# A change to a kernel

A Trainium2 kernel in Tile. Each change is traced through the code before it is run; then its result is given, and at the end why.

## The inputs

The reference program's inputs, by name, type and shape:

~~~text
x: float32 [16, 256, 512]
cond_2048: float32 [16, 512]
L0_cond_Wq: float32 [256, 256]
L0_cond_Wo: float32 [256, 256]
L2_cond_W_ih: float32 [512, 1536]
L2_cond_W_hh: float32 [512, 1536]
L2_cond_b_ih: float32 [1536]
L2_cond_b_hh: float32 [1536]
L3_cond_Wq: float32 [256, 256]
L3_cond_Wk: float32 [256, 256]
L3_cond_Wv: float32 [256, 256]
L3_cond_b: float32 [1]
~~~

## The kernel

This version passes the check below. Parts that the changes do not touch are left out, as marked.

~~~python
from contextlib import ExitStack
import numpy as np
import concourse.bass as bass
import concourse.tile as tile
from concourse import mybir
from concourse._compat import with_exitstack
F32 = mybir.dt.float32
AF = mybir.ActivationFunctionType
ALU = mybir.AluOpType
AX = mybir.AxisListType
PSUM = bass.MemoryType.PSUM
P = 128
NEG = -1e30
# ... lines 14 to 19 stand in the diff
    cols, parts, at = {}, [], 0
    def put(name, a):
        nonlocal at
        full = np.zeros((P, a.shape[1]), np.float32)
        full[: a.shape[0]] = a
        cols[name] = (a.shape[0], at, a.shape[1])
        parts.append(full)
        at += a.shape[1]
    def sections(n, H, dk, R):
        J = P // R
        slot, sub = np.arange(P) % R, np.arange(P) // R
# ... lines 31 to 44 left out
        pack = np.zeros((P, H // J, 32), np.float32)
        back = np.zeros((P, H // J, P), np.float32)
# ... lines 47 to 50 left out
        put("back" + n, back.reshape(P, -1))
    put("ident", np.eye(P, dtype=np.float32))
    put("quarter", (np.arange(P)[:, None] // 32 == np.arange(4)[None, :]).astype(np.float32))
    sections("0", H0, DK0, R0)
    cols["late"] = at
    sections("3", H3, DK3, R3)
    selC = np.zeros((P, 2, P), np.float32)
    for gp in range(2):
        for r in range(P):
# ... lines 60 to 65 stand in the diff
            gsel[base + j, 32 * j : 32 * j + 32] = 1.0
# ... lines 67 to 72 stand in the diff
    nc = tc.nc
    KC = D // P
    NT = T // P
    cpool = ctx.enter_context(tc.tile_pool(name="cpool", bufs=1))
    late = cols["late"]
    C = {0: cpool.tile([P, late], F32, tag="consts", name="C")}
    nc.sync.dma_start(out=C[0], in_=consts[:, 0:late])
    def cst(name):
        rows, at, n = cols[name]
        return C[0][0:rows, at : at + n] if at < late else C[late][0:rows, at - late : at - late + n]
    ident = cst("ident")
    cond_sb = cpool.tile([B, T], F32, tag="cond", name="cond_sb")
    nc.sync.dma_start(out=cond_sb, in_=cond)
# ... lines 86 to 91 stand in the diff
    def load_rows(t, w):
        for f in range(NT):
            nc.sync.dma_start(out=t[:, f], in_=w[f * P : (f + 1) * P, :])
    def load_square(pool, w, name):
        t = pool.tile([P, KC, D], F32, tag=name, name=name)
        nc.sync.dma_start(out=t, in_=w.rearrange("(oc p) c -> p oc c", p=P))
        return t
    def transposed(psm, wnat, oc, kc, name):
        ps = psm.tile([P, T], F32, tag="psm", name=name)
        nc.tensor.transpose(ps[:, 0:P], wnat[:, oc, kc * P : (kc + 1) * P], ident)
        return ps
    def projection(psm, wnat, flat, padded, R, dk, name):
        if padded is not None:
            nc.vector.memset(padded, 0.0)
        for oc in range(KC):
            for kc in range(KC):
                ps = transposed(psm, wnat, oc, kc, f"{name}t{oc}{kc}")
                if flat is not None:
                    nc.scalar.copy(flat[:, kc, oc * P : (oc + 1) * P], ps[:, 0:P])
                if padded is not None:
                    nh = P // dk
                    dst = padded[:, kc, oc * nh * R : (oc + 1) * nh * R].rearrange("p (h r) -> p h r", r=R)
                    nc.vector.tensor_copy(dst[:, :, 0:dk], ps[:, 0:P].rearrange("p (h i) -> p h i", i=dk))
    ENG = {mybir.EngineType.PE, mybir.EngineType.DVE, mybir.EngineType.Activation, mybir.EngineType.Pool}
    LEAD = 5
    class Attention:
        def __init__(self, es, n, H, dk, R, n_tiles, n_small, homes=None):
            self.n, self.H, self.dk, self.R = n, H, dk, R
            self.J = P // R
            self.G = H // self.J
            self.NG = B * self.G
            self.work = es.enter_context(tc.tile_pool(name=f"work{n}", bufs=2))
            pS = es.enter_context(tc.tile_pool(name=f"pS{n}", bufs=1, space=PSUM))
            self.pS = [pS.tile([P, 2, T], F32, tag=f"pS{i}", name=f"pS{n}_{i}") for i in range(n_tiles)]
            self.at = 0
            self.pav = es.enter_context(tc.tile_pool(name=f"pav{n}", bufs=1, space=PSUM))
# ... lines 128 to 133 stand in the diff
                nc.gpsimd.memset(v, 0.0)
                nc.gpsimd.memset(v[:, :, :, dk : dk + 1], 1.0)
                self.V.append(v)
                m = hold.tile([P, NT * P], F32, tag=f"nm{i}", name=f"nm{n}_{i}") if homes is None else homes[2 + i]
                m = m.rearrange("p (c r) -> p c r", r=P)
                nc.gpsimd.memset(m, 0.0)
                self.NM.append(m)
            self.qa, self.ka, self.e, self.acc, self.avs, self.rec = ({} for _ in range(6))
            self.tasks = {}
        def put(self, beat, where, f):
            self.tasks.setdefault((beat, where), []).append(f)
        def small(self, name):
            return self.psm.tile([P, T], F32, tag="psm", name=f"{name}_{self.n}")
        def scores(self):
            t = self.pS[self.at % len(self.pS)]
            self.at += 1
            return t
        def mask_rows(self, b):
            rows = self.work.tile([2, T], F32, tag="rows", name=f"rows{self.n}_{b}", bufs=1)
            nc.sync.dma_start(out=rows[0:1, :], in_=cond[b : b + 1, :])
            nc.sync.dma_start(out=rows[1:2, :], in_=onem[b : b + 1, :])
            return rows
# ... lines 156 to 162 stand in the diff
            v = self.V[b % 2]
            ps = self.small(f"pv_{b}_{half}").rearrange("p (c d) -> p c d", d=D)
            for c in range(2):
                tcn = 2 * half + c
                for kc in range(KC):
                    nc.tensor.matmul(ps[:, c], lhsT=xs[:, kc, tcn * P : (tcn + 1) * P], rhs=wT[:, kc, :],
                                     start=(kc == 0), stop=(kc == KC - 1))
            for c in range(2):
                nc.scalar.copy(v[:, 2 * half + c, :, 0 : self.dk], ps[:, c].rearrange("p (h i) -> p h i", i=self.dk))
        def project(self, b, g, xs, w, name):
            ps = self.small(f"p{name}_{b}_{g}")
            for kc in range(KC):
                nc.tensor.matmul(ps, lhsT=w[:, kc, g * P : (g + 1) * P], rhs=xs[:, kc, :],
                                 start=(kc == 0), stop=(kc == KC - 1))
            return ps
        def q_tile(self, G):
            self.qa[G] = self.work.tile([P, T], F32, tag="qa", name=f"qa{self.n}_{G}", bufs=3)
            return self.qa[G]
        def k_tile(self, G):
            self.ka[G] = self.work.tile([P, T], F32, tag="ka", name=f"ka{self.n}_{G}", bufs=3)
            return self.ka[G]
# ... lines 184 to 214 left out
        def weigh(self, n):
            G, kc = divmod(n, NT)
            b, g = divmod(G, self.G)
            R = self.R
            if kc == 0:
                self.acc[G] = self.pav.tile([P, T], F32, tag="pav", name=f"pav{self.n}_{G}")
            for j in range(self.J):
                nc.tensor.matmul(self.acc[G][R * j : R * j + R, :], lhsT=self.V[b % 2][:, kc, g * self.J + j, :],
                                 rhs=self.e[n][:, j, :], start=(kc == 0), stop=(kc == NT - 1))
            if kc == NT - 1:
                self.avs[G] = self.work.tile([P, T], F32, tag="avs", name=f"avs{self.n}_{G}", bufs=self.G + 3)
                nc.scalar.copy(self.avs[G], self.acc[G])
# ... lines 227 to 239 left out
        def normalize(self, b, g):
            G = b * self.G + g
            ps = self.small(f"back_{G}")
            back = cst("back" + self.n).rearrange("p (g c) -> p g c", c=P)
            nc.tensor.matmul(ps, lhsT=back[:, g], rhs=self.rec[b].rearrange("p q c -> p (q c)"), start=True, stop=True)
            pbs = self.work.tile([P, T], F32, tag="pbs", name=f"pbs{self.n}_{G}", bufs=2)
            nc.scalar.copy(pbs, ps)
            nc.gpsimd.tensor_tensor(self.avs[G], self.avs[G], pbs, ALU.mult)
# ... lines 248 to 274 left out
        src, acc = xp[b // 2 % 2], xT[:, j, b : b + 2, t0:t1]
# ... lines 276 to 279 left out
    with ExitStack() as es:
# ... lines 281 to 290 left out
        with tc.tile_pool(name="setup0", bufs=1) as sp, tc.tile_pool(name="psetup0", bufs=2, space=PSUM) as pss:
            wnat = load_square(sp, Wq0, "wq0nat")
# ... lines 293 to 295 left out
            for dc in range(KC):
                nc.sync.dma_start(out=wonat[:, dc, :, 0:DK0], in_=wo_v[dc])
            xs = {b: load_x(b) for b in range(3)}
            projection(pss, wnat, wqT, wqP, R0, DK0, "wq0")
            for dc in range(KC):
                flat = wonat[:, dc].rearrange("p h r -> p (h r)")
                for g in range(G0):
# ... lines 303 to 314 stand in the diff
        def masks0(b):
            rows = at.mask_rows(b)
            mk = at.mask_k(b, rows, cst("selK0"))
            ps = at.small(f"pmq_{b}")
            nc.tensor.matmul(ps, lhsT=cst("selQ0"), rhs=rows, start=True, stop=True)
            mq = at.work.tile([P, T], F32, tag="mq", name=f"mq_{b}", bufs=1)
            nc.scalar.copy(mq, ps)
            masks[b] = (mk, mq)
        def project0(b, g):
            mk, mq = masks[b]
            ps = at.project(b, g, xs[b], wqP, "q")
            G = b * at.G + g
# ... lines 327 to 341 left out
        for b in range(B):
# ... lines 343 to 353 left out
            for j in range(NT):
                at.put(o + 23 + 2 * j, "end", lambda b=b, j=j: finish0(b, j))
            if b % 2 and b < B - 1:
                for i in range(NT * TAPS // 2):
                    j, k = divmod(2 * i, TAPS)
                    at.put(o + 24 + 2 * j + i, "end", lambda b=b, j=j, k=k: conv(j, b - 1, (k, k + 1), 0, D))
        with tc.manual_schedule(engines=ENG):
            at.run()
# ... lines 362 to 374 stand in the diff
        gp = es.enter_context(tc.tile_pool(name="gru", bufs=2))
        gw = es.enter_context(tc.tile_pool(name="gruw", bufs=1))
        psg = es.enter_context(tc.tile_pool(name="psg", bufs=1, space=PSUM))
        psw = es.enter_context(tc.tile_pool(name="psw", bufs=2, space=PSUM))
        whh = gw.tile([P, NT, 3 * T], F32, tag="whh", name="whh")
# ... lines 380 to 384 left out
        for at_row, col, src, g in ((0, 0, bi, GATE_R), (4, 0, bh, GATE_R), (0, 1, bi, GATE_N), (36, 0, bh, GATE_N),
                                    (64, 0, bi, GATE_Z), (68, 0, bh, GATE_Z)):
# ... lines 387 to 391 left out
        def state(t):
            slot = hist[t // WIN % 2][:, t % WIN]
# ... lines 394 to 436 left out
        def step(t):
# ... lines 438 to 453 left out
            omzT = gp.tile([P, P], F32, tag="omzT", name=f"omzT_{t}")
            nc.vector.transpose(omzT, omz)
            def mine(tl):
                return tl.rearrange("p (f r) -> p f r", r=2 * B)[:, :, B * (t % 2) : B * (t % 2) + B]
            nn = gp.tile([P, NT, B], F32, tag="nn", name=f"nn_{t}")
            nc.scalar.activation(nn, mine(preT), AF.Tanh)
            d = gp.tile([P, NT, B], F32, tag="d", name=f"d_{t}")
            nc.vector.tensor_tensor(d, nn, before, ALU.subtract)
# ... lines 462 to 467 stand in the diff
        windows = {}
        with tc.manual_schedule(engines=ENG):
            for w in range(2):
                windows[w] = take_window(w * WIN)
            for half in input_parts(0):
                for f in half:
                    f()
            for t in range(D):
                if t % 2 == 0:
                    ahead = input_parts(t // 2 + 1) if t + 2 < D else ([], [])
# ... lines 478 to 480 left out
                for j, k, t0, t1 in rest[4 * t : 4 * t + 4]:
                    conv(j, B - 2, (k,), t0, t1)
                if t % WIN == 0 and t:
                    add_window(nc.gpsimd, t - WIN)
# ... lines 485 to 539 stand in the diff
    import concourse.bacc as _bacc
    from concourse.bass_utils import run_bass_kernel_spmd as _run
    nc = _bacc.Bacc("TRN2", target_bir_lowering=False, num_devices=1)
    consts, cols = host_constants()
    arrays, args = {}, []
    for name in _INS:
        a = np.ascontiguousarray(inputs[name])
        arrays[f"in_{name}_dram"] = a
        args.append(nc.dram_tensor(f"in_{name}_dram", a.shape, mybir.dt.from_np(a.dtype), kind="ExternalInput").ap())
    arrays["in_consts_dram"] = consts
    args.append(nc.dram_tensor("in_consts_dram", consts.shape, F32, kind="ExternalInput").ap())
# ... lines 551 to 555 left out
~~~

## The check

Each version is built for the chip and then run in the instruction-level simulator with its race detector on. The run must end, and the outputs must be finite and agree with the reference within bounds. A version can fail by a data race, a semaphore race, a deadlock, NaN or inf, wrong values, a read of memory that it has not written, or a refusal by the build. The simulator fills memory that was never written with NaN and refuses most reads of bytes that still belong to an earlier tile. Tile gives a tile its slot at its first write; tiles of one tag take their slots in the order in which the code first writes them, while other ready work may be reordered; a deadlock over slots is found when the kernel is built.

## Change 1, to the kernel above

~~~diff
--- before.py
+++ after.py
@@ -14,6 +14,7 @@
 B, D, T = 16, 256, 512
 H0, DK0, R0 = 8, 32, 64
 H3, DK3, R3 = 16, 16, 32
+ROOM = 320
 TAPS = 16
 XPAD = 16
 def host_constants():
@@ -60,6 +61,27 @@
             if r % R3 < DK3:
                 selC[r, gp, 64 * gp + DK3 * (r // R3) + r % R3] = 1.0
     put("selC", selC.reshape(P, 2 * P))
+    slot, sub = np.arange(P) % R3, np.arange(P) // R3
+    extra = [DK3, 0]
+    pack = np.zeros((P, 4, 32), np.float32)
+    back = np.zeros((P, 4, P), np.float32)
+    for g in range(4):
+        e = extra[g % 2]
+        pack[:, g] = (slot == e)[:, None] & ((4 * g + sub)[:, None] == np.arange(32)[None, :] % H3)
+        mine = (slot // DK3 == g % 2)
+        back[:, g] = (np.arange(P)[:, None] % 32 == (4 * g + sub)[None, :]) & mine[None, :]
+    put("packC", pack.reshape(P, -1))
+    put("backC", back.reshape(P, -1))
+    for q in range(2):
+        e, mine = extra[q], (slot // DK3 == q)
+        put(f"slotC{q}", (sub % 2 == q).astype(np.float32)[:, None])
+        put(f"headC{q}", mine.astype(np.float32)[:, None])
+        put(f"scaleC{q}", (np.float32(0.25) * mine).astype(np.float32)[:, None])
+        put(f"oneC{q}", (slot == e).astype(np.float32)[:, None])
+        put(f"maxC{q}", (slot == e + 1).astype(np.float32)[:, None])
+    put("iota", np.broadcast_to(np.arange(ROOM, dtype=np.float32), (P, ROOM)))
+    put("upto", np.triu(np.ones((P, P), np.float32)))
+    put("ones", np.ones((P, P), np.float32))
     gsel = np.zeros((P, P), np.float32)
     for base in (0, 32, 64):
         for j in range(4):
@@ -67,6 +89,89 @@
             gsel[base + 4 + j, 32 * j : 32 * j + 32] = 1.0
     put("gsel", gsel)
     return np.concatenate(parts, axis=1), cols
+class Slot:
+    i = None
+    def __init__(self):
+        self.enders = []
+class Slots:
+    def __init__(self, n):
+        self.free_at = {i: 0.0 for i in range(n)}
+    def new(self):
+        return Slot()
+    def take(self, slot):
+        return self, slot
+    def free(self, slot, *nodes):
+        slot.enders = list(nodes)
+        for n in nodes:
+            n.frees.append((self, slot))
+class Node:
+    def __init__(self, engine, dur, prio, deps, takes, emit, mode):
+        self.engine, self.dur, self.prio, self.deps, self.takes, self.emit, self.mode = engine, dur, prio, deps, takes, emit, mode
+        self.frees, self.users, self.end = [], [], None
+class Plan:
+    HOP, SLACK, SWITCH, STAY = 0.15, 0.12, 0.2, 0.25
+    def __init__(self):
+        self.nodes = []
+    def slots(self, n):
+        return Slots(n)
+    def add(self, engine, dur, prio, after, emit, mode=None):
+        deps = [x for x in after if isinstance(x, Node)]
+        node = Node(engine, dur, prio, deps, [x for x in after if not isinstance(x, Node)], emit, mode)
+        self.nodes.append(node)
+        return node
+    def order(self):
+        for n in self.nodes:
+            n.left = len(n.deps)
+            for d in n.deps:
+                d.users.append(n)
+        ready = [n for n in self.nodes if not n.left]
+        at, out, mode = {}, [], None
+        def wish(n):
+            return n.prio - self.STAY if n.engine == "PE" and n.mode == mode else n.prio
+        def begin(n):
+            t = 0.0 if n.engine == "SP" else at.get(n.engine, 0.0)
+            for d in n.deps:
+                t = max(t, d.end + (0.04 if d.engine == n.engine else self.HOP))
+            need = {}
+            for res, _ in n.takes:
+                need[res] = need.get(res, 0) + 1
+            for res, k in need.items():
+                free = sorted(res.free_at.values())
+                if len(free) < k:
+                    return None
+                t = max(t, free[k - 1])
+            return t
+        while ready:
+            starts = [(t, n) for n in ready if (t := begin(n)) is not None]
+            assert starts, "no instruction can go on"
+            first = min(t for t, _ in starts)
+            best = {}
+            for t, n in starts:
+                if t <= first + self.SLACK and (n.engine not in best or wish(n) < wish(best[n.engine][1])):
+                    best[n.engine] = (t, n)
+            t, n = min(best.values(), key=lambda x: x[0])
+            for res, slot in n.takes:
+                slot.i = min(res.free_at, key=lambda i: (res.free_at[i], i))
+                del res.free_at[slot.i]
+            n.end = t + n.dur
+            if n.engine == "PE":
+                n.end += self.SWITCH if n.mode != mode else 0.0
+                mode = n.mode
+            at[n.engine] = n.end
+            for res, slot in n.frees:
+                if all(e.end is not None for e in slot.enders):
+                    res.free_at[slot.i] = max(e.end for e in slot.enders) + self.HOP
+            ready.remove(n)
+            for u in n.users:
+                u.left -= 1
+                if not u.left:
+                    ready.append(u)
+            out.append(n)
+        assert len(out) == len(self.nodes)
+        return out
+    def run(self):
+        for n in self.order():
+            n.emit()
 @with_exitstack
 def tile_kernel(ctx: ExitStack, tc: tile.TileContext, x, cond, Wq0, Wo0, W_ih, W_hh, b_ih, b_hh,
                 Wq3, Wk3, Wv3, b3, consts, out, cols):
@@ -86,6 +191,8 @@
     onem = cpool.tile([B, T], F32, tag="onem", name="onem")
     nc.vector.tensor_scalar(onem, cond_sb, -1.0, 1.0, ALU.mult, ALU.add)
     condT = cpool.tile([P, NT, B], F32, tag="condT", name="condT")
+    posT = cpool.tile([P, NT, B], F32, tag="posT", name="posT")
+    flag = cpool.tile([1, 1], mybir.dt.int32, tag="flag", name="flag")
     xT = cpool.tile([P, NT, B, D], F32, tag="xT", name="xT")
     xp = [cpool.tile([P, NT, 2, XPAD + D], F32, tag=f"xp{i}", name=f"xp{i}") for i in range(2)]
     wih = cpool.tile([P, NT, 3 * T], F32, tag="wih", name="wih")
@@ -128,6 +235,7 @@
             self.psm = es.enter_context(tc.tile_pool(name=f"psm{n}", bufs=n_small, space=PSUM))
             hold = es.enter_context(tc.tile_pool(name=f"hold{n}", bufs=1))
             self.V, self.NM = [], []
+            self.home_mk = homes[4] if homes else None
             for i in range(2):
                 v = hold.tile([P, NT * H * R], F32, tag=f"v{i}", name=f"v{n}_{i}") if homes is None else homes[i]
                 v = v.rearrange("p (c h r) -> p c h r", c=NT, r=R)
@@ -156,7 +264,7 @@
         def mask_k(self, b, rows, selK):
             ps = self.small(f"pmk_{b}")
             nc.tensor.matmul(ps, lhsT=selK, rhs=rows, start=True, stop=True)
-            mk = self.work.tile([P, T], F32, tag="mk", name=f"mk{self.n}_{b}", bufs=1)
+            mk = self.home_mk if self.home_mk is not None else self.work.tile([P, T], F32, tag="mk", name=f"mk{self.n}_{b}", bufs=1)
             nc.scalar.activation(mk, ps, AF.Identity, bias=cst("row2" + self.n))
             return mk
         def values(self, b, half, xs, wT):
@@ -303,12 +411,31 @@
                     ps = pss.tile([P, T], F32, tag="psm", name=f"wo0t{dc}{g}")
                     nc.tensor.transpose(ps[:, 0:P], flat[:, g * P : (g + 1) * P], ident)
                     nc.vector.tensor_copy(woP[:, g, dc * P : (dc + 1) * P], ps[:, 0:P])
+            binary = sp.tile([B, T], F32, tag="binary", name="binary")
+            ones16 = sp.tile([B, 1], F32, tag="ones16", name="ones16")
+            count = sp.tile([B, 1], F32, tag="count", name="count")
+            good = sp.tile([B, 3], F32, tag="good", name="good")
+            nc.vector.memset(ones16, 1.0)
+            nc.vector.tensor_scalar(binary, cond_sb, 0.0, None, ALU.is_equal)
+            nc.vector.scalar_tensor_tensor(binary, cond_sb, 1.0, binary, ALU.is_equal, ALU.add)
+            nc.vector.tensor_reduce(good[:, 0:1], binary, AX.X, ALU.add)
+            nc.vector.tensor_reduce(count, cond_sb, AX.X, ALU.add)
+            nc.vector.tensor_scalar(good[:, 0:1], good[:, 0:1], float(T), None, ALU.is_equal)
+            nc.vector.tensor_scalar(good[:, 1:2], count, 1.0, None, ALU.is_ge)
+            nc.vector.tensor_scalar(good[:, 2:3], count, float(ROOM), None, ALU.is_le)
+            nc.vector.tensor_tensor(good[:, 0:1], good[:, 0:1], good[:, 1:2], ALU.mult)
+            nc.vector.tensor_tensor(good[:, 0:1], good[:, 0:1], good[:, 2:3], ALU.mult)
+            ps = pss.tile([P, T], F32, tag="psm", name="pgood")
+            nc.tensor.matmul(ps[0:1, 0:1], lhsT=good[:, 0:1], rhs=ones16, start=True, stop=True)
+            nc.vector.tensor_scalar(good[0:1, 1:2], ps[0:1, 0:1], float(B), None, ALU.is_equal)
+            nc.vector.tensor_copy(flag, good[0:1, 1:2])
             for j in range(NT):
                 ps = pss.tile([P, T], F32, tag="psm", name=f"condT{j}")
                 nc.tensor.transpose(ps[:, 0:B], cond_sb[:, j * P : (j + 1) * P], ident[0:B, 0:B])
                 nc.vector.tensor_copy(condT[:, j, :], ps[:, 0:B])
             for t in xp:
                 nc.gpsimd.memset(t[:, :, :, 0:XPAD], 0.0)
+        together = nc.values_load(flag[0:1, 0:1], min_val=0, max_val=1)
         at = Attention(es, "0", H0, DK0, R0, 2, 3)
         load_rows(wih, W_ih)
         masks = {}
@@ -362,13 +489,15 @@
     w3 = ctx.enter_context(tc.tile_pool(name="w3", bufs=1))
     C[late] = w3.tile([P, consts.shape[1] - late], F32, tag="consts3", name="C3")
     nc.sync.dma_start(out=C[late], in_=consts[:, late:])
-    wq3P = w3.tile([P, KC, H3 * R3], F32, tag="wq3P", name="wq3P")
-    wk3P = w3.tile([P, KC, H3 * R3], F32, tag="wk3P", name="wk3P")
+    wq3T = w3.tile([P, KC, D], F32, tag="wq3T", name="wq3T")
+    wk3T = w3.tile([P, KC, D], F32, tag="wk3T", name="wk3T")
     wv3T = w3.tile([P, KC, D], F32, tag="wv3T", name="wv3T")
-    selK3 = w3.tile([2, P], F32, tag="selK3", name="selK3")
-    b3_sb = w3.tile([2, 1], F32, tag="b3", name="b3_sb")
-    nc.sync.dma_start(out=b3_sb, in_=b3.rearrange("(o n) -> o n", o=1).broadcast_to([2, 1]))
-    nc.vector.scalar_tensor_tensor(selK3, cst("selA3"), b3_sb, cst("selK3"), ALU.mult, ALU.add)
+    b3_sb = w3.tile([P, 1], F32, tag="b3", name="b3_sb")
+    nc.sync.dma_start(out=b3_sb, in_=b3.rearrange("(o n) -> o n", o=1).broadcast_to([P, 1]))
+    top = w3.tile([P, 2], F32, tag="top", name="top")
+    for q in range(2):
+        nc.vector.scalar_tensor_tensor(top[:, q : q + 1], cst(f"oneC{q}"), b3_sb, cst(f"maxC{q}"), ALU.mult, ALU.add)
+    keysT = w3.tile([P, B], F32, tag="keysT", name="keysT")
     WIN = 16
     GATE_R, GATE_Z, GATE_N = 0, 1, 2
     with ExitStack() as es:
@@ -462,6 +591,19 @@
             m = gp.tile([P, NT, B], F32, tag="m", name=f"m_{t}")
             nc.vector.tensor_tensor(m, d, mine(omzT), ALU.mult)
             nc.vector.tensor_tensor(after, m, before, ALU.add)
+        def places():
+            ps = psw.tile([P, T], F32, tag="psm", name="places")
+            for f in range(NT):
+                for f2 in range(f + 1):
+                    nc.tensor.matmul(ps[:, f * B : (f + 1) * B], lhsT=cst("upto" if f2 == f else "ones"),
+                                     rhs=condT[:, f2, :], start=(f2 == 0), stop=(f2 == f))
+            flat = posT.rearrange("p f b -> p (f b)")
+            nc.vector.tensor_tensor(flat, ps[:, 0 : NT * B], condT.rearrange("p f b -> p (f b)"), ALU.mult)
+            nc.vector.tensor_scalar(flat, flat, -1.0, None, ALU.add)
+            for f in range(NT):
+                nc.tensor.matmul(ps[:, NT * B : NT * B + B], lhsT=cst("ones"), rhs=condT[:, f, :],
+                                 start=(f == 0), stop=(f == NT - 1))
+            nc.vector.tensor_copy(keysT, ps[:, NT * B : NT * B + B])
         wnats = [load_square(gw, w, n + "nat") for w, n in ((Wq3, "wq3"), (Wk3, "wk3"), (Wv3, "wv3"))]
         rest = [(j, k, t0, t1) for t0, t1 in ((TAIL, 64), (64, 128), (128, 192), (192, 256))
                 for j in range(NT) for k in range(TAPS)]
@@ -485,55 +627,333 @@
                     if t + WIN < D:
                         windows[t // WIN + 1] = take_window(t + WIN)
                 if t == 8:
-                    for wnat, padded, name in zip(wnats, (wq3P, wk3P, None), ("wq3", "wk3", "wv3")):
-                        projection(psw, wnat, wv3T if padded is None else None, padded, R3, DK3, name)
+                    for wnat, flat, name in zip(wnats, (wq3T, wk3T, wv3T), ("wq3", "wk3", "wv3")):
+                        projection(psw, wnat, flat, None, R3, DK3, name)
+                    places()
             add_window(nc.vector, D - WIN)
-    with ExitStack() as es:
-        homes = [t.rearrange("p a b c -> p (a b c)")[:, 0 : NT * H3 * R3] for t in xp]
-        homes += [wih[:, i, 0 : NT * P] for i in range(2)]
-        at3 = Attention(es, "3", H3, DK3, R3, 3, 1, homes)
-        xs3, mks = {}, {}
-        def turn3(b, kc):
-            if kc == 0:
-                xs3[b] = at3.work.tile([P, KC, T], F32, tag="x3", name=f"x3_{b}", bufs=3)
-            ps = at3.small(f"px3_{b}_{kc}")
-            for j in range(NT):
-                nc.tensor.transpose(ps[:, j * P : (j + 1) * P], xT[:, j, b, kc * P : (kc + 1) * P], ident)
-            nc.vector.tensor_copy(xs3[b][:, kc, :], ps)
-        def masks3(b):
-            mks[b] = at3.mask_k(b, at3.mask_rows(b), selK3)
-        def query3(b, g):
-            ps = at3.project(b, g, xs3[b], wq3P, "q")
-            nc.scalar.activation(at3.q_tile(b * at3.G + g), ps, AF.Identity, bias=cst("row13"), scale=0.25)
-        def key3(b, g):
-            ps = at3.project(b, g, xs3[b], wk3P, "k")
-            nc.vector.scalar_tensor_tensor(at3.k_tile(b * at3.G + g), ps, cst("rows3"), mks[b], ALU.add, ALU.mult)
-        selC = cst("selC")
-        def finish3(b, half):
-            ps = at3.small(f"po3_{b}_{half}")
-            for q in range(2):
-                nc.tensor.matmul(ps, lhsT=selC[:, q * P : (q + 1) * P], rhs=at3.avs[b * at3.G + 2 * half + q],
-                                 start=(q == 0), stop=(q == 1))
-            o = at3.work.tile([P, T], F32, tag="o", name=f"o_{b}_{half}")
-            nc.vector.tensor_tensor(o, xs3[b][:, half, :], ps, ALU.add)
-            nc.sync.dma_start(out=out[b, half * P : (half + 1) * P, :], in_=o)
-        for b in range(B):
-            o = 16 * b
-            at3.put(o - 13, "end", lambda b=b: turn3(b, 0))
-            at3.put(o - 9, "end", lambda b=b: turn3(b, 1))
-            at3.put(o - 8, "late", lambda b=b: masks3(b))
-            for g in range(at3.G):
-                at3.put(o + 4 * g - 7, "end", lambda b=b, g=g: query3(b, g))
-                at3.put(o + 4 * g - 6, "end", lambda b=b, g=g: key3(b, g))
-            at3.put(o - 5, "end", lambda b=b: at3.values(b, 0, xs3[b], wv3T))
-            at3.put(o - 1, "end", lambda b=b: at3.values(b, 1, xs3[b], wv3T))
-            at3.put(o + 16, "end", lambda b=b: at3.invert(b))
-            for g in range(at3.G):
-                at3.put(o + (18, 20, 21, 22)[g], "late", lambda b=b, g=g: at3.normalize(b, g))
-            at3.put(o + 26, "late", lambda b=b: finish3(b, 0))
-            at3.put(o + 28, "late", lambda b=b: finish3(b, 1))
-        with tc.manual_schedule(engines=ENG):
-            at3.run()
+    def attend_all():
+        with ExitStack() as es:
+            homes = [t.rearrange("p a b c -> p (a b c)")[:, 0 : NT * H3 * R3] for t in xp]
+            homes += [wih[:, i, 0 : NT * P] for i in range(2)] + [wih[:, 0, NT * P : NT * P + T]]
+            at3 = Attention(es, "3", H3, DK3, R3, 3, 1, homes)
+            xs3, mks = {}, {}
+            wq3P = wih[:, 2, 0 : KC * H3 * R3].rearrange("p (c n) -> p c n", c=KC)
+            wk3P = wih[:, 3, 0 : KC * H3 * R3].rearrange("p (c n) -> p c n", c=KC)
+            selK3 = at3.work.tile([2, P], F32, tag="selK3", name="selK3", bufs=1)
+            nc.vector.scalar_tensor_tensor(selK3, cst("selA3"), b3_sb[0:2], cst("selK3"), ALU.mult, ALU.add)
+            for flat, padded in ((wq3T, wq3P), (wk3T, wk3P)):
+                nc.vector.memset(padded, 0.0)
+                for kc in range(KC):
+                    nc.vector.tensor_copy(padded[:, kc].rearrange("p (h r) -> p h r", r=R3)[:, :, 0:DK3],
+                                          flat[:, kc].rearrange("p (h i) -> p h i", i=DK3))
+            def turn3(b, kc):
+                if kc == 0:
+                    xs3[b] = at3.work.tile([P, KC, T], F32, tag="x3", name=f"x3_{b}", bufs=3)
+                ps = at3.small(f"px3_{b}_{kc}")
+                for j in range(NT):
+                    nc.tensor.transpose(ps[:, j * P : (j + 1) * P], xT[:, j, b, kc * P : (kc + 1) * P], ident)
+                nc.vector.tensor_copy(xs3[b][:, kc, :], ps)
+            def masks3(b):
+                mks[b] = at3.mask_k(b, at3.mask_rows(b), selK3)
+            def query3(b, g):
+                ps = at3.project(b, g, xs3[b], wq3P, "q")
+                nc.scalar.activation(at3.q_tile(b * at3.G + g), ps, AF.Identity, bias=cst("row13"), scale=0.25)
+            def key3(b, g):
+                ps = at3.project(b, g, xs3[b], wk3P, "k")
+                nc.vector.scalar_tensor_tensor(at3.k_tile(b * at3.G + g), ps, cst("rows3"), mks[b], ALU.add, ALU.mult)
+            selC = cst("selC")
+            def finish3(b, half):
+                ps = at3.small(f"po3_{b}_{half}")
+                for q in range(2):
+                    nc.tensor.matmul(ps, lhsT=selC[:, q * P : (q + 1) * P], rhs=at3.avs[b * at3.G + 2 * half + q],
+                                     start=(q == 0), stop=(q == 1))
+                o = at3.work.tile([P, T], F32, tag="o", name=f"o_{b}_{half}")
+                nc.vector.tensor_tensor(o, xs3[b][:, half, :], ps, ALU.add)
+                nc.sync.dma_start(out=out[b, half * P : (half + 1) * P, :], in_=o)
+            for b in range(B):
+                o = 16 * b
+                at3.put(o - 13, "end", lambda b=b: turn3(b, 0))
+                at3.put(o - 9, "end", lambda b=b: turn3(b, 1))
+                at3.put(o - 8, "late", lambda b=b: masks3(b))
+                for g in range(at3.G):
+                    at3.put(o + 4 * g - 7, "end", lambda b=b, g=g: query3(b, g))
+                    at3.put(o + 4 * g - 6, "end", lambda b=b, g=g: key3(b, g))
+                at3.put(o - 5, "end", lambda b=b: at3.values(b, 0, xs3[b], wv3T))
+                at3.put(o - 1, "end", lambda b=b: at3.values(b, 1, xs3[b], wv3T))
+                at3.put(o + 16, "end", lambda b=b: at3.invert(b))
+                for g in range(at3.G):
+                    at3.put(o + (18, 20, 21, 22)[g], "late", lambda b=b, g=g: at3.normalize(b, g))
+                at3.put(o + 26, "late", lambda b=b: finish3(b, 0))
+                at3.put(o + 28, "late", lambda b=b: finish3(b, 1))
+            with tc.manual_schedule(engines=ENG):
+                at3.run()
+    def attend_together():
+        with ExitStack() as es:
+            work = es.enter_context(tc.tile_pool(name="workC", bufs=1))
+            pp = es.enter_context(tc.tile_pool(name="psumC", bufs=1, space=PSUM))
+            plan, LEADS = Plan(), 1.8
+            def tiles(name, n, shape, space=work):
+                return plan.slots(n), [space.tile(shape, F32, tag=f"{name}{i}", name=f"{name}C{i}") for i in range(n)]
+            NK, G, TAILK = 3, H3 * R3 // P, ROOM - 2 * P
+            V = [t.rearrange("p a b c -> p (a b c)")[:, 0 : NK * H3 * R3].rearrange("p (c h r) -> p c h r", c=NK, r=R3) for t in xp]
+            V3 = [t[:, 2].rearrange("p (m q s) r -> p m q s r", m=2, q=2) for t in V]
+            E = [wih.rearrange("p a b -> p (a b)")[:, i * 4 * T : (i + 1) * 4 * T].rearrange("p (j t) -> p j t", t=T) for i in range(3)]
+            vs, es_ = plan.slots(2), plan.slots(3)
+            qs, Q = tiles("q", 4, [P, T])
+            ks, K = tiles("k", 4, [P, ROOM + P])
+            ms, NM = [plan.slots(1) for _ in range(2)], [work.tile([P, NT, P], F32, tag=f"nm{i}", name=f"nmC{i}") for i in range(2)]
+            NT3 = [work.tile([P, NT, 4], F32, tag=f"nt{i}", name=f"ntC{i}") for i in range(2)]
+            as_, A = tiles("a", 7, [P, T])
+            x3s, X3 = tiles("x3", 3, [P, KC, T])
+            xks, XK = tiles("xk", 2, [P, KC, 3 * P])
+            gs, GA = tiles("ga", 2, [P, NT, ROOM])
+            us, UB = plan.slots(2), [t.rearrange("p a b c -> p (a b c)")[:, NK * H3 * R3 : NK * H3 * R3 + ROOM] for t in xp]
+            mks, MK = tiles("mk", 2, [P, 2, ROOM])
+            ds, PB = tiles("pb", 2, [P, T])
+            rs, RE = tiles("re", 1, [P, P])
+            rrs, RR = tiles("rr", 1, [P, 4, P])
+            os_, O = tiles("o", 2, [P, T])
+            pairs, S = tiles("s", 3, [P, 2, T], pp)
+            banks, SM = tiles("sm", 1, [P, T], pp)
+            accs, AV = tiles("av", 1, [P, T], pp)
+            for i in range(2):
+                nc.gpsimd.memset(V[i], 0.0)
+                for q, e in ((0, DK3), (1, 0)):
+                    nc.gpsimd.memset(V[i][:, 0:2, q::2, e : e + 1], 1.0)
+                    for odd in range(2):
+                        nc.gpsimd.memset(V3[i][64 * odd : 64 * odd + 64, :, q, odd::2, e : e + 1], 1.0)
+                nc.gpsimd.memset(NM[i], 0.0)
+            def gather(b, g0):
+                ub, mk, ga, xk, x3, v = us.new(), mks.new(), gs.new(), xks.new(), x3s.new(), vs.new()
+                n = plan.add("DVE", 0.4, g0 - 4, [us.take(ub)], lambda: nc.vector.tensor_scalar(
+                    UB[ub.i], cst("iota"), keysT[:, b : b + 1], NEG, ALU.is_ge, ALU.mult))
+                for q in range(2):
+                    n = plan.add("DVE", 0.4, g0 - 4, [n] + ([mks.take(mk)] if q == 0 else []), lambda q=q: nc.vector.tensor_scalar(
+                        MK[mk.i][:, q], UB[ub.i], cst(f"oneC{q}"), top[:, q : q + 1], ALU.mult, ALU.add))
+                us.free(ub, n)
+                made = n
+                for f in range(NT):
+                    n = plan.add("DVE", 0.4, g0 - 5, [gs.take(ga)] if f == 0 else [n], lambda f=f: nc.vector.tensor_scalar(
+                        GA[ga.i][:, f], cst("iota"), posT[:, f, b : b + 1], None, ALU.is_equal))
+                moved, turned = [], []
+                for kc in range(KC):
+                    sm = banks.new()
+                    def product(kc=kc, sm=sm):
+                        for f in range(NT):
+                            nc.tensor.matmul(SM[sm.i][:, 0:ROOM], lhsT=xT[:, f, b, kc * P : (kc + 1) * P], rhs=GA[ga.i][:, f],
+                                             start=(f == 0), stop=(f == NT - 1))
+                    m = plan.add("PE", 2.15, g0 - 4.2 + 0.2 * kc, [n, banks.take(sm)] + ([xks.take(xk)] if kc == 0 else moved), product)
+                    c = plan.add("ACT", 0.5, g0 - 4.2, [m],
+                                 lambda kc=kc, sm=sm: nc.scalar.copy(XK[xk.i][:, kc, 0:ROOM], SM[sm.i][:, 0:ROOM]))
+                    c = plan.add("ACT", 0.3, g0 - 4.2, [c],
+                                 lambda kc=kc, sm=sm: nc.scalar.copy(XK[xk.i][:, kc, ROOM:], SM[sm.i][:, 2 * P : ROOM]))
+                    banks.free(sm, c)
+                    moved.append(c)
+                gs.free(ga, m)
+                for kc in range(KC):
+                    sm = banks.new()
+                    def turn(kc=kc, sm=sm):
+                        for j in range(NT):
+                            nc.tensor.transpose(SM[sm.i][:, j * P : (j + 1) * P], xT[:, j, b, kc * P : (kc + 1) * P], ident)
+                    m = plan.add("PE", 0.45, g0 - 3.6 + 0.2 * kc, [banks.take(sm)] + ([x3s.take(x3)] if kc == 0 else turned), turn)
+                    c = plan.add("DVE", 0.7, g0 - 3.6, [m], lambda kc=kc, sm=sm: nc.vector.tensor_copy(X3[x3.i][:, kc], SM[sm.i]))
+                    banks.free(sm, c)
+                    turned.append(c)
+                v_done = []
+                for c0 in range(0, NK, 2):
+                    sm = banks.new()
+                    some = range(c0, min(c0 + 2, NK))
+                    def values(some=some, sm=sm, c0=c0):
+                        for c in some:
+                            for kc in range(KC):
+                                nc.tensor.matmul(SM[sm.i][:, (c - c0) * D : (c - c0 + 1) * D],
+                                                 lhsT=XK[xk.i][:, kc, c * P : c * P + P], rhs=wv3T[:, kc],
+                                                 start=(kc == 0), stop=(kc == KC - 1))
+                    m = plan.add("PE", 0.86 * len(some), g0 - 1.6 + 0.2 * c0, moved + v_done + [banks.take(sm)] + ([] if c0 else [vs.take(v)]), values)
+                    for c in some:
+                        def spread(c=c, sm=sm, c0=c0):
+                            src = SM[sm.i][:, (c - c0) * D : (c - c0 + 1) * D]
+                            if c < 2:
+                                dst = V[v.i][:, c].rearrange("p (h q) r -> p h (q r)", q=2).rearrange("p h (m i) -> p h m i", i=DK3)
+                                nc.scalar.copy(dst[:, :, 0::3], src.rearrange("p (h m i) -> p h m i", m=2, i=DK3))
+                                return
+                            src = src.rearrange("p (m s q i) -> p m s q i", m=2, q=2, i=DK3)
+                            for q in range(2):
+                                for odd in range(2):
+                                    r = slice(64 * odd, 64 * odd + 64)
+                                    nc.scalar.copy(V3[v.i][r, :, q, odd::2, DK3 * q : DK3 * q + DK3], src[r, :, odd::2, q])
+                        m2 = plan.add("ACT", 0.4 if c < 2 else 1.0, g0 - 1.6, [m], spread)
+                        v_done.append(m2)
+                    banks.free(sm, m2)
+                return mk, xk, x3, v, moved, turned, v_done, made, m
+            def heads(b, hp, g0, mk, xk, x3, moved, turned, made):
+                gp, done = g0 + 2 * hp, [[], []]
+                qt, kt = [qs.new() for _ in range(2)], [ks.new() for _ in range(2)]
+                for w, x_, X_, deps, name, n, dur in ((wq3T, x3, X3, turned, "q", T, 1.72), (wk3T, xk, XK, moved + [made], "k", ROOM, 1.1)):
+                    sm = banks.new()
+                    def product(w=w, x_=x_, X_=X_, n=n, sm=sm):
+                        for kc in range(KC):
+                            nc.tensor.matmul(SM[sm.i][:, 0:n], lhsT=w[:, kc, hp * P : (hp + 1) * P], rhs=X_[x_.i][:, kc, 0:n],
+                                             start=(kc == 0), stop=(kc == KC - 1))
+                    m = plan.add("PE", dur, gp - 2.6 + 0.1 * (name == "k"), deps + [banks.take(sm)] + [(qs if name == "q" else ks).take(x) for x in (qt if name == "q" else kt)], product)
+                    for q in range(2):
+                        if name == "q":
+                            c = plan.add("ACT", 0.7, gp - 2.6, [m], lambda q=q, sm=sm: nc.scalar.activation(
+                                Q[qt[q].i], SM[sm.i], AF.Identity, bias=cst(f"oneC{q}"), scale=cst(f"scaleC{q}")))
+                        else:
+                            c = plan.add("DVE", 0.6, gp - 2.5, [m], lambda q=q, sm=sm: nc.vector.scalar_tensor_tensor(
+                                K[kt[q].i][:, 0:ROOM], SM[sm.i][:, 0:ROOM], cst(f"headC{q}"), MK[mk.i][:, q], ALU.mult, ALU.add))
+                        done[q].append(c)
+                    banks.free(sm, c)
+                last = c
+                for q in range(2):
+                    def diagonal(q=q):
+                        k = K[kt[q].i]
+                        for odd in range(2):
+                            nc.vector.tensor_scalar(k[:, ROOM + 64 * odd : ROOM + 64 * odd + 64], k[:, 2 * P : ROOM],
+                                                    cst(f"slotC{odd}"), None, ALU.mult)
+                    done[q].append(plan.add("DVE", 0.35, gp - 2.4, [done[q][-1]], diagonal))
+                return qt, kt, done, m, last
+            def group(g, b, gn, qt, kt, ready, v, v_done):
+                q, R, J = g % 2, R3, P // R3
+                nm, e_at = ms[q].new(), [DK3, 0][q]
+                maxed, first = [], []
+                for part in range(3):
+                    st = [pairs.new() for _ in range(2 if part < 2 else 1)]
+                    def scores(part=part, st=st):
+                        if part < 2:
+                            for j in range(J):
+                                for u in range(2):
+                                    c = (2 * part + u) * P
+                                    nc.tensor.matmul(S[st[j // 2].i][:, j % 2, u * 2 * P : (u + 1) * 2 * P], lhsT=Q[qt.i][R * j : R * j + R, c : c + P],
+                                                     rhs=K[kt.i][R * j : R * j + R, 0 : 2 * P], start=True, stop=True)
+                            return
+                        for qc in range(NT):
+                            for jp in range(2):
+                                r = slice(2 * R * jp, 2 * R * jp + 2 * R)
+                                nc.tensor.matmul(S[st[0].i][:, jp, qc * P : (qc + 1) * P], lhsT=Q[qt.i][r, qc * P : (qc + 1) * P],
+                                                 rhs=K[kt.i][r, ROOM:], start=True, stop=True)
+                    m = plan.add("PE", 0.9, gn - LEADS + part / 3, ready + [pairs.take(x) for x in st] + (first or [ms[q].take(nm)]), scores,
+                                 mode=32 if part < 2 else 64)
+                    first = first or [m]
+                    for jp in range(len(st)):
+                        def most(part=part, jp=jp, st=st):
+                            if part < 2:
+                                dst = NM[q][:, 2 * part : 2 * part + 2, 2 * R * jp : 2 * R * jp + 2 * R].rearrange("p u (j r) -> p j u r", r=R)
+                                nc.vector.tensor_reduce(dst[:, :, :, e_at + 1], S[st[jp].i].rearrange("p j (u k) -> p j u k", u=2),
+                                                        AX.X, ALU.max, negate=True)
+                                return
+                            for pair in range(2):
+                                src = S[st[0].i][:, pair].rearrange("p (c j k) -> p c j k", c=NT, j=2)
+                                nc.vector.tensor_reduce(NT3[q][:, :, 2 * pair : 2 * pair + 2], src, AX.X, ALU.max, negate=True)
+                        n = plan.add("DVE", 1.25 if part < 2 else 1.4, gn - LEADS + part / 3, [m], most)
+                        pairs.free(st[jp], n)
+                        maxed.append(n)
+                def join():
+                    dst = NM[q].rearrange("p c (j r) -> p c j r", r=R)[:, :, :, e_at + 1]
+                    nc.vector.tensor_tensor(dst, dst, NT3[q], ALU.min)
+                maxed = [plan.add("DVE", 0.15, gn - 2, maxed, join)]
+                sm = banks.new()
+                def turn():
+                    for qc in range(NT):
+                        nc.tensor.transpose(SM[sm.i][:, qc * P : (qc + 1) * P], NM[q][:, qc], ident)
+                m = plan.add("PE", 0.45, gn - 0.4, maxed + [banks.take(sm)], turn)
+                ms[q].free(nm, m)
+                shifted = plan.add("DVE", 0.7, gn - 2, [m], lambda: nc.vector.tensor_tensor(Q[qt.i], Q[qt.i], SM[sm.i], ALU.add))
+                banks.free(sm, shifted)
+                acc, last, scored = accs.new(), None, []
+                for kc in range(NK):
+                    e = es_.new()
+                    st = [pairs.new() for _ in range(2 if kc < 2 else 1)]
+                    def scores(kc=kc, st=st):
+                        for j in range(J if kc < 2 else 2):
+                            r = slice(R * j, R * j + R) if kc < 2 else slice(2 * R * j, 2 * R * j + 2 * R)
+                            nc.tensor.matmul(S[st[j // 2].i][:, j % 2, :], lhsT=K[kt.i][r, kc * P : kc * P + P] if kc < 2 else K[kt.i][r, ROOM:],
+                                             rhs=Q[qt.i][r, :], start=True, stop=True)
+                    m = plan.add("PE", 0.88, gn + kc / NK, [shifted] + [pairs.take(x) for x in st], scores, mode=32 if kc < 2 else 64)
+                    scored.append(m)
+                    done = []
+                    for jp in range(len(st)):
+                        x = plan.add("ACT", 1.05, gn + kc / NK, [m] + (done or [es_.take(e)]),
+                                     lambda jp=jp, st=st, e=e: nc.scalar.activation(E[e.i][:, 2 * jp : 2 * jp + 2], S[st[jp].i], AF.Exp))
+                        pairs.free(st[jp], x)
+                        done.append(x)
+                    def weigh(kc=kc, e=e):
+                        if kc < 2:
+                            for j in range(J):
+                                nc.tensor.matmul(AV[acc.i][R * j : R * j + R, :], lhsT=V[v.i][:, kc, 8 * (g // 2) + 2 * j + q],
+                                                 rhs=E[e.i][:, j], start=(kc == 0), stop=False)
+                            return
+                        for jp in range(2):
+                            nc.tensor.matmul(AV[acc.i][2 * R * jp : 2 * R * jp + 2 * R, :],
+                                             lhsT=V3[v.i][:, g // 2, q, 2 * jp : 2 * jp + 2].rearrange("p s r -> p (s r)"),
+                                             rhs=E[e.i][:, jp], start=False, stop=True)
+                    last = plan.add("PE", 0.88, gn + kc / NK + 0.2, done + v_done + ([accs.take(acc)] if kc == 0 else [last]), weigh,
+                                    mode="c32" if kc < 2 else "c64")
+                    es_.free(e, last)
+                qs.free(qt, *scored)
+                ks.free(kt, *scored)
+                a = as_.new()
+                c = plan.add("ACT", 0.6, gn - 1, [last, as_.take(a)], lambda: nc.scalar.copy(A[a.i], AV[acc.i]))
+                accs.free(acc, c)
+                return a, c, last
+            def finish(b, g0, a, done, x3):
+                sm, re, rr = banks.new(), rs.new(), rrs.new()
+                pack = cst("packC").rearrange("p (g c) -> p g c", c=32)
+                back = cst("backC").rearrange("p (g c) -> p g c", c=P)
+                def collect(sm=sm):
+                    for g in range(G):
+                        for qt in range(4):
+                            nc.tensor.matmul(SM[sm.i][32 * qt : 32 * qt + 32, 0:P], lhsT=pack[:, g],
+                                             rhs=A[a[g].i][:, qt * P : (qt + 1) * P], start=(g == 0), stop=(g == G - 1))
+                m = plan.add("PE", 0.85, g0 + G + 0.2, done + [banks.take(sm), rs.take(re)], collect, mode="c32")
+                c = plan.add("DVE", 1.0, g0 + G, [m], lambda sm=sm: nc.vector.reciprocal(RE[re.i], SM[sm.i][:, 0:P]))
+                banks.free(sm, c)
+                c = plan.add("DVE", 0.7, g0 + G, [c, rrs.take(rr)], lambda: nc.vector.tensor_tensor(
+                    RR[rr.i], RE[re.i].unsqueeze(1).broadcast_to([P, 4, P]), cst("quarter").unsqueeze(2).broadcast_to([P, 4, P]), ALU.mult))
+                rs.free(re, c)
+                scaled = []
+                for g in range(G):
+                    sm, pb = banks.new(), ds.new()
+                    m = plan.add("PE", 0.86, g0 + G + 0.4 + 0.2 * g, [c, banks.take(sm), ds.take(pb)], lambda g=g, sm=sm: nc.tensor.matmul(
+                        SM[sm.i], lhsT=back[:, g], rhs=RR[rr.i].rearrange("p q c -> p (q c)"), start=True, stop=True))
+                    n = plan.add("ACT", 0.6, g0 + G - 1, [m], lambda sm=sm, pb=pb: nc.scalar.copy(PB[pb.i], SM[sm.i]))
+                    banks.free(sm, n)
+                    n = plan.add("POOL", 1.3, g0, [n], lambda g=g, pb=pb: nc.gpsimd.tensor_tensor(A[a[g].i], A[a[g].i], PB[pb.i], ALU.mult))
+                    ds.free(pb, n)
+                    scaled.append(n)
+                rrs.free(rr, m)
+                for half in range(KC):
+                    o = os_.new()
+                    n = plan.add("POOL", 1.3, g0 + 0.1 * half, scaled[2 * half : 2 * half + 2] + [os_.take(o)], lambda half=half, o=o: nc.gpsimd.tensor_tensor(
+                        O[o.i], A[a[2 * half].i], A[a[2 * half + 1].i], ALU.add))
+                    as_.free(a[2 * half], n)
+                    as_.free(a[2 * half + 1], n)
+                    n = plan.add("POOL", 1.3, g0 + 0.1 * half, [n], lambda half=half, o=o: nc.gpsimd.tensor_tensor(O[o.i], O[o.i], X3[x3.i][:, half], ALU.add))
+                    d = plan.add("SP", 3.0, g0, [n], lambda half=half, o=o: nc.sync.dma_start(out=out[b, half * P : (half + 1) * P, :], in_=O[o.i]))
+                    os_.free(o, d)
+                x3s.free(x3, n)
+            for b in range(B):
+                g0 = b * G
+                mk, xk, x3, v, moved, turned, v_done, made, v_last = gather(b, g0)
+                a, done = [], []
+                for hp in range(KC):
+                    qt, kt, ready, k_last, mk_last = heads(b, hp, g0, mk, xk, x3, moved, turned, made)
+                    for q in range(2):
+                        g = 2 * hp + q
+                        r = group(g, b, g0 + g, qt[q], kt[q], ready[q], v, v_done)
+                        a.append(r[0])
+                        done.append(r[1])
+                xks.free(xk, k_last, v_last)
+                mks.free(mk, mk_last)
+                vs.free(v, r[2])
+                finish(b, g0, a, done, x3)
+            with tc.manual_schedule(engines=ENG):
+                plan.run()
+    with tc.If(together > 0) as cmp:
+        attend_together()
+    with cmp.Else():
+        attend_all()
 _INS = ['x', 'cond_2048', 'L0_cond_Wq', 'L0_cond_Wo', 'L2_cond_W_ih', 'L2_cond_W_hh', 'L2_cond_b_ih', 'L2_cond_b_hh',
         'L3_cond_Wq', 'L3_cond_Wk', 'L3_cond_Wv', 'L3_cond_b']
 def kernel(**inputs):
~~~

### Trace

1. The diff, hunk by hunk.
 - Constants: `ROOM = 320`, plus packC, backC, slotC/headC/scaleC/oneC/maxC, iota, upto and ones, all in the late section.
 - `Slot`, `Slots`, `Node`, `Plan`: a host-side list scheduler that orders the emits.
 - cpool: posT and flag.
 - Attention: an optional `home_mk`.
 - setup0: a test of cond into flag, then `values_load`.
 - w3: wq3T/wk3T flat, b3 on 128 partitions, top, keysT.
 - GRU: `places()` writes posT and keysT; the projections become flat.
 - Tail: `attend_all` (old path, padded weights in wih) and `attend_together` (compacted keys), under `tc.If`/`Else`.

2. Flag. binary = (cond==0)+(cond==1), its row sum compared with 512; count is tested from 1 to 320. `ps[0:1, 0:1]` is good.T @ ones16 over 16 rows, compared with 16. Each column of good is written before it is read, and flag is written by `tensor_copy(flag, good[0:1, 1:2])` before `values_load`. A mask outside the limits takes Else, so the 320 bound cannot cut keys off.

3. `places()`. For f=0 one matmul with upto; for f=3 three with ones, then upto. `triu` as lhsT gives sum over k<=m, an inclusive count. Each group starts after the previous one in the bank has ended, so `start` clearing the whole bank's bits destroys no open sum. posT = count*cond-1, so unmasked tokens get -1 and match no iota. keysT is the total on every partition. Columns 64:80 are written while DVE may read 0:64 of the same bank; Tile serialises two engines on one bank of one tile. The constants are in `C[late]`, loaded before.

4. PSUM in `attend_together`: s is 3 tiles of 2 banks, sm 1, av 1: eight banks exactly, with the GRU pools closed by their ExitStack.
 Do different row tiles meet in a bank? For mode 32, `S[st[j // 2].i][:, j % 2, ...]` puts j=0,1,2,3 in four separate banks; u=0,1 share a bank but also a row tile. In part 2, jp=0,1 have banks 0 and 1. Reuse comes after a DVE or ACT read of the tile. The Trainium skill's PSUM page warns against row tiles sharing a bank; these do not.

5. Accumulation into AV. kc=0 starts four 32-partition column tiles, kc=1 adds, kc=2 adds two 64-partition tiles with `start=False`. The bits of all four quadrants were set at kc=0 over all 512 columns, so the last adds. Matmuls complete in order, and weighs chain through `last`. In `collect`, four quadrants are open together, each started at g=0; the zero region is per quadrant, so none clears another.

6. Views. wih has 4*1536 = 6144 floats; three E of 2048 fill it exactly. xp has 4*2*272 = 2176; V takes 1536, UB 320, ending at 1856. In Else, the two NM buffers use wih rows 0 and 1 columns 0:512, mk row 0 columns 512:1024, and the weights rows 2 and 3 columns 0:1024: disjoint.

7. Unwritten bytes? XK: 0:320, then 320:384 from `SM[..., 2 * P : ROOM]`, 64 columns. K: 0:320, then two runs of 64 by `diagonal`, reaching 448. V is zeroed in full, then ones. NM is zeroed; NT3 is written in two pairs before `join`. With kc=2 only `E[:, 0:2]` is written, and weigh reads jp 0 and 1. RE reads 128 partitions, all written by the four qt. UB, MK and GA are written before use by plan dependencies.

8. Head algebra. Group g, lane j is head 8*(g//2)+2j+q. For c<2, `0::3` picks slots 0:16 of the even head and 16:32 of the odd. For c=2, src is (m s q i), so head = 8m+2s+q, stored at V3[m,q,s] on rows 64*(s%2); weigh at jp takes s=2jp and 2jp+1, matching the 64*odd rows that `slotC{odd}` leaves in the diagonal K. The ones sit at slot 16 for q=0 and slot 0 for q=1, equal to `e`.
 Denominators: pack duplicates 16 sums into 32 columns, so every reciprocal has a nonzero input; back reads only p%32 < 16. The sum of A[2*half] and A[2*half+1] lands on channel 128*half+32j+16q+i. Correct.

9. Maximum and mask. Q is 0.25*q, 1 at e and 0 at e+1; K has b3 (+NEG past the count) at e and 1 at e+1. The first pass is thus unshifted. Reduce with negate writes -max; `join` by min is right for negated maxima. After the transpose, only row e+1 of Q changes. The second pass is score-max, at most about 0, and padding exps to 0. No inf follows.

10. Operand rules. Pool operands A, PB, O, X3 are SBUF. DVE takes at most one PSUM tensor in each place, and its SBUF inputs start at partition 0 together. ScalarE spreads at partition 64 from 64.

11. Does the plan free a slot too early? `xks.free(xk, k_last, v_last)` waits for both enders. `vs.free(v, r[2])` names only group 3's last weigh; could group 2 weigh later? Its priority is a full unit lower, there is one acc, and its heads come no later. By priorities the order holds, though no explicit edge closes it. Likewise `mks.free` names hp=1's last K, with hp=0's two units earlier.
 Can the plan run dry? An sm user takes its destination slot along with the bank, so sm always drains. Four qs serve two head pairs; as_ 7 covers a finished batch plus three groups, and finish needs no new a. E's three slots could starve the acc owner only if a later group overtook a whole group. Emission gives a linear program order over fixed tiles, so Tile's semaphores have no cycle of slots.

12. SBUF, in bytes. workC: q 8192, k 7168, nm 4096, nt 128, a 14336, x3 12288, xk 6144, ga 10240, mk 5120, pb 4096, re 512, rr 2048, o 4096: 78464.
 Held: xT 65536, xp 17408, wih 24576, cond and onem 4096, condT and posT 512, flat weights 6144, small ones about 160.
 Constants: new late columns 128+512+10+320+128+128 = 1226; selC 256, gsel 128, and ident plus quarter 132. Each section has pack 128 and back 512, and by the names used about 3*128+3 more; lines 31 to 44 are left out. That makes about 1159 and 2637 columns, 15184 bytes.
 Total about 212080 against about 208 KiB. It fits by under 1 KiB if the unseen puts are those named; this sum is not closed exactly. In Else, mk and both padded weights moved into wih, which offsets the constants' growth.

13. Control. `Else` directly follows `If`, pools open and close within each branch, and flag is in cpool. How the builder combines `manual_schedule` with `If`, the Trainium skill does not say.

14. Weighing. No arithmetic, bank, coverage or operand fault was found. The residual risks are the SBUF margin (refusal by the build) and the slots freed by priority alone. The riskiest new access is V overwritten for batch b+2, closed in practice by the group priorities together with the single acc. The forecast is a pass.

Verdict before the run: it passes the check (chance of passing: 71 in 100).

### Result

The version passed the check. It also gave the right result on a Trainium2 chip.

## Why change 1 passed

A near version produced NaN or inf:

~~~text
NonfiniteError: dt.float32@sC2_27822_set:[[1024, 128], [1, 1024]]_acted has 1 nonfinite elements, 0.000762939453125%
~~~

From that version to this one:

~~~diff
--- before.py
+++ after.py
@@ -862,5 +862,5 @@
                 shifted = plan.add("DVE", 0.7, gn - 2, [m], lambda: nc.vector.tensor_tensor(Q[qt.i], Q[qt.i], SM[sm.i], ALU.add))
                 banks.free(sm, shifted)
-                acc, last = accs.new(), None
+                acc, last, scored = accs.new(), None, []
                 for kc in range(NK):
                     e = es_.new()
@@ -872,4 +872,5 @@
                                              rhs=Q[qt.i][r, :], start=True, stop=True)
                     m = plan.add("PE", 0.88, gn + kc / NK, [shifted] + [pairs.take(x) for x in st], scores, mode=32 if kc < 2 else 64)
+                    scored.append(m)
                     done = []
                     for jp in range(len(st)):
@@ -891,6 +892,6 @@
                                     mode="c32" if kc < 2 else "c64")
                     es_.free(e, last)
-                qs.free(qt, m)
-                ks.free(kt, m)
+                qs.free(qt, *scored)
+                ks.free(kt, *scored)
                 a = as_.new()
                 c = plan.add("ACT", 0.6, gn - 1, [last, as_.take(a)], lambda: nc.scalar.copy(A[a.i], AV[acc.i]))
@@ -901,5 +902,5 @@
                 pack = cst("packC").rearrange("p (g c) -> p g c", c=32)
                 back = cst("backC").rearrange("p (g c) -> p g c", c=P)
-                def collect():
+                def collect(sm=sm):
                     for g in range(G):
                         for qt in range(4):
@@ -907,5 +908,5 @@
                                              rhs=A[a[g].i][:, qt * P : (qt + 1) * P], start=(g == 0), stop=(g == G - 1))
                 m = plan.add("PE", 0.85, g0 + G + 0.2, done + [banks.take(sm), rs.take(re)], collect, mode="c32")
-                c = plan.add("DVE", 1.0, g0 + G, [m], lambda: nc.vector.reciprocal(RE[re.i], SM[sm.i][:, 0:P]))
+                c = plan.add("DVE", 1.0, g0 + G, [m], lambda sm=sm: nc.vector.reciprocal(RE[re.i], SM[sm.i][:, 0:P]))
                 banks.free(sm, c)
                 c = plan.add("DVE", 0.7, g0 + G, [c, rrs.take(rr)], lambda: nc.vector.tensor_tensor(
~~~

The likeliest break is host-side slot accounting. `order()` fixes program order, and for SBUF tiles such as Q and K Tile then protects whatever order results. A Q or K slot freed too early therefore gives a wrong operand, not a race.

The three second-pass score nodes of a group depend on `shifted` and on pair slots, not on each other. kc 0 and 1 need two of the three pairs, while kc 2 needs one (`range(2 if kc < 2 else 1)`). `begin` can therefore let kc 2 start while an earlier one lacks a pair. `STAY` (0.25) alone cannot put it ahead, since each later kc has a priority 1/3 higher in number. The rule comes from the code: `free` gives the slot back once every listed ender has an `end`. `qs.free(qt, *scored)` and `ks.free(kt, *scored)` list all three second-pass readers; the first-pass ones end before `shifted`.

The near version had `qs.free(qt, m)` and `ks.free(kt, m)`, with `m` the kc 2 node. The `sm=sm` lines change nothing here: `banks` has one slot, so every `sm.i` is 0 when the emits run. When that one was planned early, a later head pair could take Q and K before kc 0 or 1 read them. A late score then meets rows whose maximum was not subtracted for it, and Exp can overflow.

The message fits: `sC2` is a pair tile, 128 x 1024 is `[P, 2, T]`, and one of 131072 elements is 0.00076 %. `_acted` is likely the Exp output. Which group and chunk were displaced is not shown.

The trace in hindsight. The forecast was right, but the riskiest place was missed. Step 11 tested the frees of xk, v and mk, and never the Q and K frees, where the near version failed. Step 9's "No inf follows" holds only while Q and K keep their owner, which `*scored` secures.

Step 11 is false in "only if a later group overtook a whole group": three kc 2 chunks of three groups would already fill the three E slots, since weighs run in kc order. That plan did not arise here.

Step 12's sums recount to 78464 and 212080, but rest partly on left-out lines. The pass settles that space, the If with `manual_schedule`, and the V slot on this plan.

To carry over. In a hand-written scheduler that hands out buffer slots, check that each slot's free names every reader that no dependency orders before the named one; a chunk needing fewer resources can overtake its earlier siblings.
